# A change to a kernel

A Trainium2 kernel in raw Bass. Each change is traced through the code before it is run; then its result is given, and at the end why.

## The inputs

From the reference program:

~~~python
kernel_name = 'mk_macaron_d2_jaxref_r8_85de09'
~~~

The reference program's inputs, by name, type and shape:

~~~text
L0_attn_in_features: float32 [4, 512, 128]
L0_attn_q_proj_weight: float32 [128, 128]
L0_attn_k_proj_weight: float32 [128, 128]
L0_attn_v_proj_weight: float32 [128, 128]
L0_attn_o_proj_weight: float32 [128, 128]
L0_ffn_gate_w: float32 [16, 128]
L0_ffn_gate_bias: float32 [16]
L0_ffn_Wg: float32 [16, 64, 128]
L0_ffn_Wu: float32 [16, 64, 128]
L0_ffn_Wd: float32 [16, 128, 64]
L0_ffn_Ws_g: float32 [128, 128]
L0_ffn_Ws_u: float32 [128, 128]
L0_ffn_Ws_d: float32 [128, 128]
L1_attn_Wa: float32 [128, 128]
L1_attn_Wx: float32 [128, 128]
L1_attn_ba: float32 [128]
L1_attn_bx: float32 [128]
L1_attn_Lam: float32 [128]
L1_ffn_wg: float32 [128, 8]
L1_ffn_w1: float32 [8, 128, 512]
L1_ffn_b1: float32 [8, 512]
L1_ffn_w2: float32 [8, 512, 128]
L1_ffn_b2: float32 [8, 128]
~~~

## The kernel

This version passes the check below. Parts that the changes do not touch are left out, as marked.

~~~python
from contextlib import ExitStack
import concourse.bass as bass
from concourse import mybir
F32 = mybir.dt.float32
F32R = mybir.dt.float32r
BF16 = mybir.dt.bfloat16
U32 = mybir.dt.uint32
ALU = mybir.AluOpType
ACT = mybir.ActivationFunctionType
X = mybir.AxisListType.X
XY = mybir.AxisListType.XY
P = 128
B, S = 4, 512
TB = S // P
NT = B * TB
E0, I0, G0, TOPG, TOPK = 16, 64, 4, 2, 4
NH, DH = 16, 8
HG = NH // 4
E1, H1 = 8, 512
CAP = B * S // E1
HC = H1 // P
R_TOK, R_GATE, R_MEAN, R_RSTD, ROW = P, P + 1, P + 2, P + 3, P + 4
EPS = 1e-5
BIG = 1e30
C_ID, C_TRI, C_MASK, C_MG, C_NI8, C_E256, C_CQ, C_CK, C_KB, C_TOK = 0, 128, 256, 384, 416, 424, 432, 433, 434, 435
C_N = C_TOK + NT
# ... lines 27 to 32 stand in the diff
Q_UNITS = ([(0, 0, 4, P)] + [(1, h, 2, 2 * P) for h in (0, 2)] + [(2, h, 1, 3 * P) for h in range(4)] +
           [(3, h, 1, 4 * P) for h in range(4)])
K_UNITS = ([(0, h, 1, 4 * P) for h in range(4)] + [(1, h, 1, 3 * P) for h in range(4)] +
           [(2, h, 2, 2 * P) for h in (0, 2)] + [(3, 0, 4, P)])
UN = len(K_UNITS)
K_LAST = [max(n for n, u in enumerate(K_UNITS) if u[0] == k) for k in range(TB)]
def build(nc, x_in, wup, wdn, proj, w1, w2, vecs, bias0, b2, consts, out):
    ctx = ExitStack()
    with ctx:
        def sb(name, shape, dt=F32):
            return ctx.enter_context(nc.sbuf_tensor(name, shape, dt))
        def sem(name):
            return ctx.enter_context(nc.semaphore(name))
        xs = sb("xs", [P, NT, ROW])
        xn = sb("xn", [P, NT, P])
        stats = sb("stats", [P, 2, TB, 6])
        veps = sb("veps", [P, 2, TB])
        mhalf = sb("mhalf", [P, TB])
        xh = [sb(f"xh{i}", [P, S], F32R) for i in range(3)]
        xl = [sb(f"xl{i}", [P, S], F32R) for i in range(3)]
        cst = sb("cst", [P, C_N])
        identb = sb("identb", [P, P], BF16)
        maskb = sb("maskb", [P, P], BF16)
        trib = sb("trib", [P, P], BF16)
        onesb = sb("onesb", [P, P], BF16)
        mgb = sb("mgb", [P, 32], BF16)
        arena_f = sb("arena_f", [P, 8192])
        arena_r = sb("arena_r", [P, 8192], F32R)
        stage = arena_f[:, 0:4096]
        wuh = sb("wuh", [P, W_N], F32R)
        wul = sb("wul", [P, W_N], F32R)
        wds = sb("wds", [P, 9, P])
        pjh = sb("pjh", [P, PJ_N], F32R)
        pjl = sb("pjl", [P, PJ_N], F32R)
        w1h, w1l = arena_r[:, 0:4096], arena_r[:, 4096:8192]
        w2s = arena_f[:, 4096:8192].rearrange("p (c m) -> p c m", m=P)
        vec = sb("vec", [P, V_B1 + E1 * HC])
        b0s = sb("b0s", [P, E0])
# ... lines 71 to 91 left out
              for i in range(2)]
        mpad = [sb(f"mpad{i}", [P, TB, P]) for i in range(2)]
        pt = [arena_f[:, S * i:S * i + S] for i in range(8)]
        pair = sb("pair", [P, 2048])
        ots = [pair[:, S * i:S * i + S] for i in range(2)]
        orec = sb("orec", [P, TB, 4])
        oh_, ol_ = sb("oh_", [P, S], F32R), sb("ol_", [P, S], F32R)
        otok = [pair[:, 1024 + S * i:1024 + S * i + S].rearrange("p (t h c) -> p t h c", t=TB, h=NH) for i in range(2)]
        lg, ex, wt, we = (sb(n, [P, TB, E1]) for n in ("lg", "ex", "wt", "we"))
        t4 = sb("t4", [P, 7, TB])
        ohb = sb("ohb", [P, NT, E1], BF16)
        idx_s, idx_t = sb("idx_s", [P, NT], U32), sb("idx_t", [P, NT], U32)
        xd = sb("xd", [P, NT, ROW])
        xe = [sil[:, i, 0:CAP].rearrange("p (t d) -> p t d", d=P) for i in range(2)]
        dh, dl = ([x[i][:, 0:CAP] for i in range(2)] for x in (xh, xl))
        hT = [pair[:, 1024 * i:1024 * i + 1024].rearrange("p (c t) -> p c t", c=HC) for i in range(2)]
        eos = [act[:, i, 0:CAP].rearrange("p (t d) -> p t d", d=P) for i in range(2)]
        empty = sb("empty", [P, ROW])
        rr, ii = arena_f[:, 0:2048], arena_f[:, 2048:4096]
        xf = sb("xf", [P, B * S])
        aa = xn[:, :, :].rearrange("p t d -> p (t d)")
        c8, one = sb("c8", [P, 1]), sb("one", [P, 1])
        ps = ctx.enter_context(nc.psum_tensor("ps", [P, 8, 512], F32))
        GU = [ps[:, 2 * i:2 * i + 2, :] for i in range(2)]
        TRB = [ps[:, 4 + i, :] for i in range(2)]
        YB = ps[:, 6, :]
        MB = ps[:, 7, :]
        SL = [ps[:, i, :] for i in range(6)]
        disp = [nc.dram_tensor(f"disp{m}", (E1 * CAP, ROW), F32, kind="Internal").ap() for m in range(2)]
        x_mid = nc.dram_tensor("x_mid", (B * S, P), F32, kind="Internal").ap()
        tok_out = [x_mid, out]
        ident = cst[:, C_ID:C_ID + P]
# ... lines 124 to 129 stand in the diff
        presets = sem("presets")
        pool_own = sem("pool_own")
        w_hi, w_lo = sem("w_hi"), sem("w_lo")
        dve = sem("dve")
        ln_stat, ln_rstd, ln_xn = sem("ln_stat"), sem("ln_rstd"), sem("ln_xn")
        xt_hi, xt_lo = sem("xt_hi"), sem("xt_lo")
        misc, misc_free = sem("misc"), sem("misc_free")
        up_done, silu_done, mul_done, cw_done = sem("up_done"), sem("silu_done"), sem("mul_done"), sem("cw_done")
        tr_done, at_done, dn_done, y_read = sem("tr_done"), sem("at_done"), sem("dn_done"), sem("y_read")
        routed, sig_done = sem("routed"), sem("sig_done")
        p1_done, p2_done, pv_done = sem("p1_done"), sem("p2_done"), sem("pv_done")
        max_done, exp_done, tri_done, pv_read = sem("max_done"), sem("exp_done"), sem("tri_done"), sem("pv_read")
        kz_in = [sem(f"kz_in{i}") for i in range(3)]
        x_att = sem("x_att")
        o_hi, o_lo = sem("o_hi"), sem("o_lo")
        lg_sub, lg_exp = sem("lg_sub"), sem("lg_exp")
        oh_done, idx_done, scat = sem("oh_done"), sem("idx_done"), sem("scat")
        in_xd = [sem(f"in_xd{e}") for e in range(E1)]
        d_hi, up1, ha, hb, dn1, eo_done = (sem(n) for n in ("d_hi", "up1", "ha", "hb", "dn1", "eo_done"))
        eo_out = [sem(f"eo_out{i}") for i in range(2)]
        gat = [sem(f"gat{b}") for b in range(B)]
        eo_idx, xe_done, kept = sem("eo_idx"), sem("xe_done"), sem("kept")
        rg_mm, rg_sig, rg_a, rg_a2, rg_sq, rg_y = (sem(n) for n in ("rg_mm", "rg_sig", "rg_a", "rg_a2", "rg_sq", "rg_y"))
        lam_abs, lam_exp, lam_done = sem("lam_abs"), sem("lam_exp"), sem("lam_done")
        NG, NU, NF = B * HG, UN * B * HG, 3 * NT
        P_LAG, V_LAG = 14, 18
        STEPS = range(NU + V_LAG)
        side = {}
        def put(key, i, *op):
            side.setdefault((key, i), []).append(op)
        def front(key, i, st, b, steps):
            for n, name in steps:
# ... lines 162 to 164 left out
        front("pre", 0, ST_F0, 0, L0_FRONT)
        for b in range(1, B):
            front("f0", 3 * TB * (b - 1), ST_F0, b, L0_FRONT)
        for i in range(-30, NU + V_LAG + 20):
            for name, every, shift, count in (("S", UN * HG, -30, B), ("A", UN * HG, -26, B), ("T", UN * HG, -23, B),
# ... lines 170 to 173 left out
                if rest == 0 and 0 <= n < count:
                    if i < 0:
                        put("f0", NF + 2 + i // 2, name, ST_AT, n)
# ... lines 177 to 180 left out
        front("at", NU - 60, ST_F1, 0, [(3 * n, name) for n, (_, name) in enumerate(L0_FRONT)])
        for b in range(1, B):
            front("f1", 3 * TB * (b - 1), ST_F1, b, L0_FRONT)
# ... lines 184 to 194 left out
        for i, (name, b) in enumerate(RG_ORDER):
# ... lines 196 to 201 left out
        KEYS = [("pre", 11), ("f0", NF + 3), ("at", len(STEPS)), ("f1", NF + 3), ("m0", 8), ("rg", len(RG_ORDER)), ("m1", 0)]
# ... lines 203 to 206 left out
        for key, count in KEYS:
            for i in range(count):
# ... lines 209 to 218 left out
                if key in ("f0", "f1"):
                    if i < NF:
                        plan_pe.append(("up", int(key[1]), i))
# ... lines 222 to 226 left out
                    if 0 <= i - P_LAG < NU:
                        slots.append(("P2", i - P_LAG))
                        plan_pe.append(("P2", 0, i - P_LAG))
                    g, n = divmod(i - V_LAG, UN)
                    if i >= V_LAG and n in K_LAST:
                        plan_pe.append(("PV", 0, TB * g + K_LAST.index(n)))
            if key in ("m0", "m1"):
                for e in range(-1, E1 + 1):
                    if e + 1 < E1:
                        use("XT", int(key[1]), e + 1)
                    if 0 <= e < E1:
                        plan_pe.append(("U1", int(key[1]), e))
                    if e >= 1:
                        plan_pe.append(("D1", int(key[1]), e - 1))
        at = {op: i for i, op in enumerate(nmisc)}
        first_rg = at["T", ST_RG, 0]
        ln = {op: i for i, op in enumerate(norms)}
        part = {op: 2 if op[0] == ST_M0 else op[1] % 2 for op in norms}
        C_CASTS = 4 + 3
        PRESETS = 1 + 1 + 2 + 2 + 1
        hi_at = {op: i for i, op in enumerate(op for op in nmisc if op[0] in "TQK")}
        block = ctx.enter_context(nc.Block())
        def tile(st, b, j):
            return xn[:, TB * b + j, :]
        def sum_unit(j):
            return TB * (j // UN) + K_UNITS[j % UN][0]
        def router_tiles(st, b):
            return slice(TB * b, TB * b + TB)
        def router_step(st, b):
            return b if st == ST_M0 else B + b
        @block.sync
        def _(sp):
# ... lines 259 to 265 stand in the diff
            sp.dma_start(xs[:, TB:NT, 0:P], xv[:, TB:NT, :]).then_inc(in_xr, 16)
            sp.dma_start(b2s[:, :, :], b2.partition_broadcast(P)).then_inc(in_v, 16)
            sp.wait_ge(presets, PRESETS)
# ... lines 269 to 275 stand in the diff
                if g >= 3:
                    sp.wait_ge(p2_done, UN * (g - 2))
                for h in range(4):
                    r = slice(32 * h, 32 * h + 32)
                    sp.dma_start(kz[g % 3][r, h, :].bitcast(F32), krow[g % 2][r, :].bitcast(F32)).then_inc(kz_in[g % 3], 16)
            for g in range(NG):
                key_rows(g)
            sp.wait_ge(pv_done, TB * NG)
            sp.dma_start(stage, w1).then_inc(in_w1, 16)
            sp.dma_start(w2s, w2).then_inc(in_w2, 16)
            def by_token(dram, b):
                return dram[S * b:S * b + S, :].rearrange("(t p) d -> p t d", p=P)
            for m in range(2):
                for b in range(B):
                    if m == 0:
                        sp.wait_ge(y_read, NT + TB * (b + 1))
                    else:
                        sp.wait_ge(misc_free, at["YT", ST_RG, b] + 1)
                    sp.dma_start(by_token(tok_out[m], b), xs[:, TB * b:TB * b + TB, 0:P]).then_inc(kept, 16)
                for e in range(E1):
                    sp.wait_ge(scat, 16 * NT * (m + 1))
                    n = CAP // P
                    sp.dma_start(xd[:, n * e:n * e + n, :],
                                 disp[m][CAP * e:CAP * e + CAP, :].rearrange("(t p) d -> p t d", p=P)).then_inc(in_xd[e], 16)
                for i in range(2):
                    sp.wait_ge(eo_out[i], 16 * NT // 2 * (m + 1))
                if m == 0:
                    for b in range(B):
                        sp.dma_start(xs[:, TB * b:TB * b + TB, 0:P], by_token(x_mid, b)).then_inc(gat[b], 16)
            sp.wait_ge(kept, 16 * 2 * B)
        @block.gpsimd
        def _(pool):
# ... lines 308 to 356 left out
            def besides(key, i):
                for name, st, b in beside(key, i):
                    if name == "S":
                        power(st, b)
                    if name == "D":
                        dispatch(st, b)
                    if name == "E":
                        square(b)
            for key, count in KEYS:
                for i in range(count):
                    besides(key, i)
                    if key in ("f0", "f1") and i < NF:
                        weigh(int(key[1]), i)
                    if key == "at" and 0 <= i - P_LAG < NU:
                        diagonal(i - P_LAG)
                if key == "pre":
                    pool.memset(arena_r[:, 0:6144].bitcast(F32), 0.0).then_inc(presets, 1)
                    pool.memset(arena_f[:, 4096:8192], 0.0).then_inc(pool_own, 1)
                    for i in range(2):
                        pool.memset(mpad[i][:, :, :], 0.0).then_inc(presets, 1)
                    pool.wait_ge(pool_own, 3)
                    for i in range(2):
                        pool.memset(va[i][:, :, :, DH], 1.0).then_inc(presets, 1)
                    pool.memset(onesb[:, :], 1.0).then_inc(presets, 1)
                if key in ("m0", "m1"):
                    collect(int(key[1]))
        @block.scalar
        def _(sc):
            def split_hi(dst, src, wait, value):
                sc.wait_ge(wait, value)
                sc.copy(dst, src).then_inc(w_hi, 1)
            sc.wait_ge(in_c, 16)
# ... lines 389 to 395 stand in the diff
                rows_t = bank(("T", st, b))
                ins = sc.copy(xh[part[st, b]][:, :], rows_t)
                if st == ST_RG:
                    ins = sc.copy(xf[:, S * b:S * b + S], rows_t)
                ins.then_inc(xt_hi, 1)
            def scores(st, b):
                s = 0 if st == ST_F0 else 1
                sc.wait_ge(misc, at["R", st, b] + 1)
                if b or s:
                    sc.wait_ge(routed, B * s + b)
                sc.activation(sig[:, :], MB[:, 0:TB * E0], ACT.Sigmoid).then_inc(misc_free, 1)
            def silu(s, i):
                n = 3 * NT * s + i
                w = 512 if i % 3 < 2 else P
                sc.wait_ge(up_done, n + 1)
                if n >= 2:
                    sc.wait_ge(mul_done, n - 1)
                sc.activation(sil[:, n % 2, 0:w], GU[n % 2][:, 0, 0:w], ACT.Silu).then_inc(silu_done, 1)
            def evac(s, i):
                n = 3 * NT * s + i
                w = 512 if i % 3 < 2 else P
                sc.wait_ge(tr_done, n + 1)
                if n >= 2:
                    sc.wait_ge(dn_done, n - 1)
                sc.copy(actT[:, n % 2, 0:w], TRB[n % 2][:, 0:w]).then_inc(at_done, 1)
            def exp_unit(j):
                _, _, nh, w = K_UNITS[j % UN]
                k = slots.index(("P2", j))
                src = SL[k % 6].rearrange("p (h q) -> p h q", h=nh)[:, :, 0:w]
                sc.wait_ge(p2_done, j + 1)
                if j >= 8:
                    sc.wait_ge(pv_done, sum_unit(j - 8) + 1)
                sc.activation(pt[j % 8][:, 0:nh * w].rearrange("p (h q) -> p h q", h=nh), src, ACT.Exp,
                              scale=DH ** -0.5).then_inc(exp_done, 1)
            def besides(key, i):
                for name, st, n in beside(key, i):
                    op = (name, st, n)
                    if name == "T":
                        hi(st, n)
                    if name == "R":
                        scores(st, n)
                    if name == "V":
                        sc.wait_ge(misc, at[op] + 1)
                        if n == 0:
                            sc.wait_ge(presets, PRESETS)
                        if n >= 2:
                            sc.wait_ge(pv_done, TB * HG * (n - 1))
                        sc.copy(va[n % 2][:, :, :, 0:DH],
                                MB.rearrange("p (t h c) -> p t h c", h=NH, c=DH)).then_inc(misc_free, 1)
                    if name == "Q":
                        sc.wait_ge(misc, at[op] + 1)
                        sc.copy(qkh[:, :], MB).then_inc(xt_hi, 1)
                    if name == "K":
                        sc.wait_ge(misc, at[op] + 1)
                        sc.activation(qkh[:, :], MB, ACT.Identity, bias=cst[:, C_KB:C_KB + 1]).then_inc(xt_hi, 1)
                    if name == "FT":
                        sc.wait_ge(misc, at[op] + 1)
                        sc.copy(oh_[:, :], MB).then_inc(o_hi, 1)
                    if name == "m1":
                        bl = router_tiles(st, n)
                        w = bl.stop - bl.start
                        sc.wait_ge(lg_sub, router_step(st, n) + 1)
                        sc.activation(ex[:, 0:w, :], lg[:, 0:w, :], ACT.Exp).then_inc(lg_exp, 1)
                    if name == "G":
                        sc.wait_ge(rg_mm, n + 1)
                        for k, dst in ((0, rr), (1, ii)):
                            ins = sc.activation(dst[:, S * n:S * n + S], GU[n % 2][:, k, :], ACT.Sigmoid,
                                                bias=vec[:, V_BA + k:V_BA + k + 1])
                        ins.then_inc(rg_sig, 1)
                    if name == "E":
                        sl = slice(S * n, S * n + S)
                        if n == 0:
                            sc.wait_ge(lam_done, 1)
                            sc.wait_ge(rg_sig, B)
                            sc.wait_ge(misc, at["T", ST_RG, B - 1] + 1)
                        sc.activation(aa[:, sl], rr[:, sl], ACT.Exp, scale=c8[:, 0:1]).then_inc(rg_a, 1)
                    if name == "H":
                        sl = slice(S * n, S * n + S)
                        sc.wait_ge(rg_a2, n + 1)
                        sc.activation(rr[:, sl], rr[:, sl], ACT.Sqrt, bias=one[:, 0:1], scale=-1.0).then_inc(rg_sq, 1)
            def sums(g):
                sc.wait_ge(pv_done, TB * g + TB)
                if g >= 2:
                    sc.wait_ge(misc, at["OT", ST_AT, g - 2] + 1)
                sc.copy(ots[g % 2], YB).then_inc(pv_read, 1)
            def moe(m):
                def relu(e):
                    n = E1 * m + e
                    sc.wait_ge(up1, n + 1)
                    if n >= 2:
                        sc.wait_ge(dn1, n - 1)
                    for c in range(2):
                        ins = sc.activation(hT[e % 2][:, c, :], GU[e % 2][:, 0, CAP * c:CAP * c + CAP], ACT.Relu,
                                            bias=vec[:, V_B1 + HC * e + c:V_B1 + HC * e + c + 1])
                    ins.then_inc(ha, 1)
                for e in range(-1, E1):
                    if e + 1 < E1:
                        sc.wait_ge(misc, at["XT", m, e + 1] + 1)
                        sc.copy(dh[(e + 1) % 2][:, :], MB[:, 0:CAP]).then_inc(d_hi, 1)
                    if e >= 0:
                        relu(e)
# ... lines 497 to 507 stand in the diff
                    if key in ("f0", "f1"):
                        if i < NF:
                            silu(int(key[1]), i)
                        if 2 <= i < NF + 2:
                            evac(int(key[1]), i - 2)
                    if key == "at":
                        if 0 <= i - P_LAG < NU:
                            exp_unit(i - P_LAG)
                        if i >= V_LAG and (i - V_LAG) % UN == UN - 1:
                            sums((i - V_LAG) // UN)
                if key in ("m0", "m1"):
                    moe(int(key[1]))
        @block.vector
        def _(v):
            steps = [0]
            def did(ins):
                steps[0] += 1
                ins.then_inc(dve, 1)
            def settle():
                v.wait_ge(dve, steps[0])
            def link(ins):
                did(ins)
                settle()
            v.memset(one[:, :], 1.0).then_inc(c_cast, 1)
            v.memset(msk[:, :, E0:], 2.0 * BIG).then_inc(c_cast, 1)
            v.wait_ge(in_c, 16)
            v.tensor_copy(xs[:, :, R_TOK], cst[:, C_TOK:C_TOK + NT]).then_inc(c_cast, 1)
            def split_lo(dst, src, high, count):
                v.wait_ge(w_hi, count)
                v.tensor_tensor(dst, src, high.bitcast(F32), ALU.subtract).then_inc(w_lo, 1)
            def norm_stats(st, b):
# ... lines 539 to 555 left out
            def half_in(st, b):
                L = ln[st, b]
                v.wait_ge(ln_xn, L + 1)
                sl = slice(TB * b, TB * b + TB)
                did(v.scalar_tensor_tensor(xs[:, sl, 0:P], xn[:, sl, :], 0.5, xs[:, sl, 0:P], ALU.mult, ALU.add))
# ... lines 561 to 585 left out
            def group_scores(st, b):
                v.wait_ge(misc_free, at["R", st, b] + 1)
                link(v.tensor_tensor(sf.rearrange("p (t e) -> p t e", e=E0), sig[:, :].rearrange("p (t e) -> p t e", e=E0),
                                     b0s[:, :].unsqueeze(1).broadcast_to([P, TB, E0]), ALU.add))
# ... lines 590 to 606 left out
            def weights(st, b):
                nb = (0 if st == ST_F0 else B) + b
# ... lines 609 to 618 left out
            def mul(s, i):
                n = 3 * NT * s + i
                w = 512 if i % 3 < 2 else P
                v.wait_ge(silu_done, n + 1)
                if n >= 3:
                    v.wait_ge(tr_done, n - 2)
                v.tensor_tensor(act[:, n % 3, 0:w], sil[:, n % 2, 0:w], GU[n % 2][:, 1, 0:w], ALU.mult).then_inc(mul_done, 1)
            def add_y(s, t):
                v.wait_ge(dn_done, 3 * NT * s + 3 * t + 3)
                v.scalar_tensor_tensor(xs[:, t, 0:P], YB[:, 0:P], 0.5, xs[:, t, 0:P], ALU.mult, ALU.add).then_inc(y_read, 1)
            def max_unit(i):
                g, n = divmod(i, UN)
                q, h0, nh, w = Q_UNITS[n]
                src = SL[slots.index(("P1", i)) % 6].rearrange("p (h k) -> p h k", h=nh)[:, :, 0:w]
                v.wait_ge(p1_done, i + 1)
                if n == 0 and g >= 2:
                    v.wait_ge(misc, at["M", ST_AT, g - 2] + 1)
                dst = mpad[g % 2][:, q, :].rearrange("p (h c) -> p h c", h=4)[:, h0:h0 + nh, 24]
                v.tensor_reduce(dst, src, X, ALU.max, negate=True).then_inc(max_done, 1)
            def rows(name, g, dst, column):
                v.wait_ge(xt_hi, hi_at[name, ST_AT, g] + 1)
                v.scalar_tensor_tensor(dst, qkh[:, :].bitcast(F32), cst[:, column:column + 1], MB,
                                       ALU.mult, ALU.add).then_inc(misc_free, 1)
            def besides(key, i):
                for name, st, n in beside(key, i):
                    op = (name, st, n)
                    if name == "S":
                        if st == ST_F0 and n == 1:
                            v.wait_ge(in_xr, 16)
                        settle_xs(st, n)
                        norm_stats(st, n)
                    if name == "A":
# ... lines 651 to 657 stand in the diff
                    if name == "r1":
                        group_mask()
                    if name == "r2":
                        settle()
                        for t in range(TB):
                            did(v.max(best[:, t, :], msk[:, t, :]))
                    if name == "r3":
                        settle()
                        for t in range(TB):
                            did(v.match_replace(left[:, t, :], best[:, t, :], msk[:, t, :], -2.0 * BIG))
                    if name == "r4":
                        weights(st, n)
                    if name == "m1":
                        first_choice(st, n)
                    if name == "m2":
                        gates(st, n)
                    if name == "m3":
                        positions(st, n)
                    if name == "M":
                        v.wait_ge(misc, at[op] + 1)
                        if n >= 2:
                            v.wait_ge(p2_done, UN * (n - 1))
                        v.tensor_tensor(qaug[n % 2][:, :], qraw[n % 2][:, :].bitcast(F32), MB,
                                        ALU.add).then_inc(misc_free, 1)
                    if name == "Q":
                        if n >= 2:
                            v.wait_ge(p1_done, UN * (n - 1))
                        rows("Q", n, qraw[n % 2][:, :], C_CQ)
                    if name == "K":
                        if n >= 2:
                            v.wait_ge(kz_in[(n - 2) % 3], 64 * ((n - 2) // 3 + 1))
                        rows("K", n, krow[n % 2][:, :], C_CK)
# ... lines 690 to 718 left out
            def settle_xs(st, b):
                if st == ST_AT:
                    v.wait_ge(y_read, TB * (b + 1))
                if st == ST_F1:
# ... lines 723 to 782 left out
                        x = xd[:, CAP // P * e + t, :]
                        ins = v.scalar_tensor_tensor(eos[e % 2][:, t, :], TRB[e % 2][:, P * t:P * t + P],
                                                     x[:, R_GATE:R_MEAN], x[:, 0:P], ALU.mult, ALU.add)
                    ins.then_inc(eo_done, 1)
                def rows_in(e):
                    n = slice(CAP // P * e, CAP // P * (e + 1))
                    v.wait_ge(in_xd[e], 16 * (m + 1))
                    if E1 * m + e >= 2:
                        v.wait_ge(misc, at["XT", m - (e < 2), (e - 2) % E1] + 1)
                    for t in range(CAP // P):
                        x = xd[:, CAP // P * e + t, :]
                        ins = v.tensor_scalar(xe[e % 2][:, t, :], x[:, 0:P], x[:, R_MEAN:R_RSTD], x[:, R_RSTD:ROW],
                                              ALU.subtract, ALU.mult)
                    ins.then_inc(xe_done, 1)
                    v.tensor_copy(idx_t[:, n], xd[:, n, R_TOK]).then_inc(eo_idx, 1)
                    for t in range(CAP // P):
                        x = xd[:, CAP // P * e + t, :]
                        did(v.scalar_tensor_tensor(x[:, 0:P], b2s[:, e, :], x[:, R_GATE:R_MEAN], x[:, 0:P],
                                                   ALU.mult, ALU.add))
                rows_in(0)
                for e in range(-1, E1 + 2):
                    if e + 1 < E1:
                        v.wait_ge(d_hi, E1 * m + e + 2)
                        v.tensor_tensor(dl[(e + 1) % 2][:, :], MB[:, 0:CAP], dh[(e + 1) % 2][:, :].bitcast(F32),
                                        ALU.subtract).then_inc(misc_free, 1)
                    if e + 2 < E1:
                        rows_in(e + 2)
                    if e >= 2:
                        settle()
                        result(e - 2)
                    if 0 <= e < E1:
                        relu(e)
            neg, mag, u, r, z, z2, a, q8 = (sp_t[:, n:n + 1] for n in range(8))
            lam = vec[:, V_LAM:V_LAM + 1]
            def magnitude():
                v.wait_ge(in_v, 48)
                link(v.tensor_scalar(neg, lam, -1.0, None, ALU.mult))
                v.tensor_tensor(mag, lam, neg, ALU.max).then_inc(lam_abs, 1)
            def softplus():
                v.wait_ge(lam_exp, 1)
                link(v.tensor_scalar(r, u, 2.0, None, ALU.add))
                link(v.reciprocal(r, r))
                link(v.tensor_tensor(z, u, r, ALU.mult))
                link(v.tensor_tensor(z2, z, z, ALU.mult))
                link(v.tensor_scalar(a, z2, 1.0 / 17, 1.0 / 15, ALU.mult, ALU.add))
                for k in (13, 11, 9, 7, 5, 3, 1):
                    link(v.tensor_scalar(a, a, z2, 1.0 / k, ALU.mult, ALU.add))
                link(v.tensor_tensor(a, a, z, ALU.mult))
                link(v.tensor_scalar(q8, neg, 0.0, None, ALU.max))
                link(v.scalar_tensor_tensor(q8, a, 2.0, q8, ALU.mult, ALU.add))
                v.tensor_scalar(c8[:, :], q8, -8.0, None, ALU.mult).then_inc(lam_done, 1)
# ... lines 834 to 842 stand in the diff
                    mul(0, i - 9)
                besides("pre", i)
            for key, count in KEYS[1:]:
                for i in range(count):
# ... lines 847 to 858 stand in the diff
                        if i >= 3 and i % 3 == 2:
                            settle()
                            add_y(int(key[1]), i // 3 - 1)
                if key == "m0":
                    softplus()
                if key in ("m0", "m1"):
                    moe(int(key[1]))
        @block.tensor
        def _(pe):
            def three(dst, ah, al, bh, bl, start=True, stop=True):
                pe.matmul(dst, ah, bh, start=start, stop=False)
                pe.matmul(dst, al, bh, start=False, stop=False)
                return pe.matmul(dst, ah, bl, start=False, stop=stop)
            def free_bank(op):
                k = at[op]
                if k == first_rg:
                    pe.wait_ge(eo_done, E1)
                if k >= first_rg + 4 and op[0] != "XT":
                    pe.wait_ge(misc_free, k - 3)
                elif k:
                    pe.wait_ge(misc_free, k)
            def T(st, b):
                L = ln[st, b]
                free_bank(("T", st, b))
                pe.wait_ge(ln_xn, L + 1)
                for j in range(TB):
                    ins = pe.transpose(bank(("T", st, b))[:, P * j:P * j + P], tile(st, b, j), ident)
                ins.then_inc(misc, 1)
            def R(st, b):
                L = ln[st, b]
                free_bank(("R", st, b))
                for j in range(TB):
                    sl = slice(P * j, P * j + P)
                    ins = three(MB[:, E0 * j:E0 * j + E0], xh[part[st, b]][:, sl], xl[part[st, b]][:, sl],
                                wuh[:, W_GATE:W_N], wul[:, W_GATE:W_N])
                ins.then_inc(misc, 1)
            def up(s, i):
                st = ST_F1 if s else ST_F0
# ... lines 897 to 907 left out
                for h in range(2):
                    c = slice(W_UNIT[k] + w * h, W_UNIT[k] + w * h + w)
                    ins = three(GU[n % 2][:, h, 0:w], xh[part[st, b]][:, sl], xl[part[st, b]][:, sl], wuh[:, c], wul[:, c])
# ... lines 911 to 936 left out
            def V(st, b):
                free_bank(("V", st, b))
                for j in range(TB):
                    sl = slice(P * j, P * j + P)
                    ins = three(MB[:, sl], xh[part[st, b]][:, sl], xl[part[st, b]][:, sl], pjh[:, V_OFF:V_OFF + P], pjl[:, V_OFF:V_OFF + P])
                ins.then_inc(misc, 1)
            def QK(name, st, g):
# ... lines 944 to 946 left out
                three(MB, pjh[:, o:o + P], pjl[:, o:o + P], xh[part[st, b]][:, :], xl[part[st, b]][:, :]).then_inc(misc, 1)
# ... lines 948 to 988 left out
            def PV(_, i):
# ... lines 990 to 997 left out
                for n, (tile_, h0, nh, _) in enumerate(K_UNITS):
# ... lines 999 to 1016 left out
            def PO(st, b):
                free_bank(("PO", st, b))
                o = slice(O_OFF, O_OFF + P)
                for j in range(TB):
                    sl = slice(P * j, P * j + P)
                    ins = three(MB[:, sl], oh_[:, sl], ol_[:, sl], pjh[:, o], pjl[:, o])
                ins.then_inc(misc, 1)
            def R1(st, b):
# ... lines 1025 to 1027 left out
                pe.wait_ge(misc_free, at["T", st, tiles.stop // TB - 1] + 1)
                for t in range(tiles.start, tiles.stop):
                    n = part[st, t // TB]
                    sl = slice(P * (t % TB), P * (t % TB) + P)
                    o = E1 * (t - tiles.start)
                    ins = three(bank(("R1", st, b))[:, o:o + E1], xh[n][:, sl], xl[n][:, sl],
                                pjh[:, G_OFF:G_OFF + E1], pjl[:, G_OFF:G_OFF + E1])
                ins.then_inc(misc, 1)
            def C(st, b):
                free_bank(("C", st, b))
                pe.wait_ge(oh_done, router_step(st, b) + 1)
                tiles = router_tiles(st, b)
                w = tiles.stop - tiles.start
                sums = bank(("C", st, b))
                pe.matmul(sums[:, 0:w * E1], trib[:, :], ohb[:, tiles, :].rearrange("p t e -> p (t e)"),
                          start=True, stop=False)
                for t in range(tiles.stop - 1):
                    first = max(t + 1 - tiles.start, 0)
                    ins = pe.matmul(sums[:, first * E1:w * E1], onesb[:, :],
                                    ohb[:, t, :].unsqueeze(1).broadcast_to([P, w - first, E1]),
                                    start=False, stop=(t == tiles.stop - 2))
                ins.then_inc(misc, 1)
            def XT(m, e):
                free_bank(("XT", m, e))
                pe.wait_ge(xe_done, E1 * m + e + 1)
                for t in range(CAP // P):
                    ins = pe.transpose(MB[:, P * t:P * t + P], xe[e % 2][:, t, :], ident)
                ins.then_inc(misc, 1)
            def U1(m, e):
                n = E1 * m + e
                pe.wait_ge(misc_free, at["XT", m, e] + 1)
                if n >= 2:
# ... lines 1060 to 1066 stand in the diff
                                dh[e % 2][:, :], dl[e % 2][:, :])
                ins.then_inc(up1, 1)
            def D1(m, e):
                n = E1 * m + e
                pe.wait_ge(ha, n + 1)
                pe.wait_ge(hb, n + 1)
                if n >= 2:
                    pe.wait_ge(eo_done, n - 1)
                if n == 0:
                    pe.wait_ge(in_w2, 16)
                for t in range(CAP // P):
                    for c in range(HC):
                        ins = pe.matmul(TRB[e % 2][:, P * t:P * t + P], hT[e % 2][:, c, P * t:P * t + P],
                                        w2s[:, HC * e + c, :], start=(c == 0), stop=(c == HC - 1))
                ins.then_inc(dn1, 1)
            def G(st, b):
                pe.wait_ge(misc_free, at["T", ST_RG, b] + 1)
                if b >= 2:
                    pe.wait_ge(rg_sig, b - 1)
                for k, o in ((0, A_OFF), (1, X_OFF)):
                    ins = three(GU[b % 2][:, k, :], pjh[:, o:o + P], pjl[:, o:o + P], xh[part[st, b]][:, :], xl[part[st, b]][:, :])
                ins.then_inc(rg_mm, 1)
            def YT(st, b):
                free_bank(("YT", ST_RG, b))
                pe.wait_ge(rg_y, b + 1)
                for j in range(TB):
                    c = S * b + P * j
                    ins = pe.transpose(bank(("YT", st, b))[:, P * j:P * j + P], rr[:, c:c + P], ident)
                ins.then_inc(misc, 1)
            pe.wait_ge(in_c, 16)
            STEP = {"T": T, "R": R, "up": up, "tr": tr, "y": y, "V": V, "M": M, "P1": P1, "P2": P2, "PV": PV, "OT": OT,
                    "FT": FT, "PO": PO, "R1": R1, "C": C, "XT": XT, "U1": U1, "D1": D1, "G": G, "YT": YT}
            for name, st, n in plan_pe:
                if name == "R" and (st, n) == (ST_F0, 0):
# ... lines 1101 to 1108 stand in the diff
                    QK(name, st, n)
                else:
                    STEP[name](st, n)
def constants(np):
    c = np.zeros((P, C_N), np.float32)
    r = np.arange(P)
    c[:, C_ID:C_ID + P] = np.eye(P)
    c[:, C_TRI:C_TRI + P] = r[:, None] < r[None, :]
    c[:, C_MASK:C_MASK + P] = np.where(r[None, :] > r[:, None], -BIG, 0)
    e = np.arange(G0)
    m = np.stack([e[None, :] > e[:, None], e[None, :] < e[:, None]], 1)
    c[:, C_MG:C_MG + 2 * G0 * G0] = m.reshape(1, -1)
    c[:, C_NI8:C_NI8 + E1] = E1 - np.arange(E1)
    c[:, C_E256:C_E256 + E1] = CAP * np.arange(E1)
    q = r % 32
    c[:, C_CQ] = np.where(q // 8 == 1, -1, 0)
    c[:, C_CK] = np.where(q // 8 == 2, -1, 0) + (q == 24)
    c[:, C_KB] = q == 24
    c[:, C_TOK:C_N] = r[:, None] + P * np.arange(NT)
    return c
def kernel(**inputs):
    import numpy as np
    import concourse.bacc as bacc
    from concourse.bass_utils import run_bass_kernel_spmd as run
    a = {k: np.asarray(v) for k, v in inputs.items()}
    Wg, Wu = (a["L0_ffn_" + k].reshape(E0 * I0, P).T for k in ("Wg", "Wu"))
    half = E0 * I0 // 2
    wup = np.concatenate([Wg[:, :half], Wu[:, :half], Wg[:, half:], Wu[:, half:],
                          a["L0_ffn_Ws_g"].T, a["L0_ffn_Ws_u"].T, a["L0_ffn_gate_w"].T], 1)
    wdn = np.concatenate([a["L0_ffn_Wd"].transpose(0, 2, 1).reshape(E0 * I0, P), a["L0_ffn_Ws_d"].T], 0)
    wdn = wdn.reshape(9, P, P).transpose(1, 0, 2)
    def heads(w):
# ... lines 1141 to 1149 left out
    laid = dict(x_in=a["L0_attn_in_features"].reshape(B * S, P), wup=wup, wdn=wdn, proj=proj, w1=w1, w2=w2,
                vecs=vecs, bias0=a["L0_ffn_gate_bias"], b2=a["L1_ffn_b2"], consts=constants(np))
# ... lines 1152 to 1161 left out
~~~

## The check

Each version is built for the chip and then run in the instruction-level simulator with its race detector on. The run must end, and the outputs must be finite and agree with the reference within bounds. A version can fail by a data race, a semaphore race, a deadlock, NaN or inf, wrong values, a read of memory that it has not written, or a refusal by the build. The simulator fills memory that was never written with NaN and refuses most reads of bytes that still belong to an earlier tile. The race detector takes semaphore waits and drains, with what follows from them, as order. Queue order serves between TensorE's matmuls and transposes, except in the row-tile case below; on another engine it does not order a compute instruction's write after an earlier compute instruction's read, whatever the distance. It also counts as data races, when nothing orders them, two engines on one PSUM bank and 32-partition quadrant, reads included; two matmuls from different row tiles of one tiling mode into one bank and quadrant; and two Pool instructions in which different Q7 cores both read or both write the same 16 partitions, the cores being counted from each operand's start partition. A wait on an engine's compute instruction covers its earlier compute instructions. Most reads of SBUF or PSUM bytes last written under another tensor's name are refused, padding included.

## Change 1, to the kernel above

~~~diff
--- before.py
+++ after.py
@@ -27,6 +27,7 @@
 W_UNIT = (0, 1024, 2048)
 W_GATE = 2304
 W_N = 2320
+W_PARTS = ((2048, 2320), (0, 1024), (1024, 2048))
 Q_OFF, K_OFF, V_OFF, O_OFF, A_OFF, X_OFF, G_OFF, PJ_N = 0, 512, 1024, 1152, 1280, 1408, 1536, 1544
 V_LAM, V_BA, V_BX, V_B1 = 0, 1, 2, 3
 ST_F0, ST_AT, ST_F1, ST_M0, ST_RG, ST_M1 = range(6)
@@ -124,6 +125,7 @@
         def bank(op):
             return MB if at[op] < first_rg or op[0] == "XT" else ps[:, 7 - (at[op] - first_rg) % 4, :]
         in_c, in_x, in_w, in_p, in_v = (sem(n) for n in ("in_c", "in_x", "in_w", "in_p", "in_v"))
+        in_wup = [sem(f"in_wup{n}") for n in range(3)]
         in_w1, in_w2, in_xr = sem("in_w1"), sem("in_w2"), sem("in_xr")
         zeroed = sem("zeroed")
         c_cast = sem("c_cast")
@@ -259,7 +261,8 @@
             xv = x_in.rearrange("(t p) d -> p t d", p=P)
             sp.dma_start(xs[:, 0:TB, 0:P], xv[:, 0:TB, :]).then_inc(in_x, 16)
             sp.dma_start(cst[:, :], consts).then_inc(in_c, 16)
-            sp.dma_start(stage[:, 0:W_N], wup).then_inc(in_w, 16)
+            for n, (first, end) in enumerate(W_PARTS):
+                sp.dma_start(stage[:, first:end], wup[:, first:end]).then_inc(in_wup[n], 16)
             sp.dma_start(b0s[:, :], bias0.partition_broadcast(P)).then_inc(in_v, 16)
             sp.dma_start(vec[:, :], vecs).then_inc(in_v, 16)
             sp.dma_start(wds[:, :, :], wdn).then_inc(in_p, 16)
@@ -269,7 +272,7 @@
             for m in range(2):
                 sp.dma_start(disp[m].rearrange("(t p) d -> p t d", p=P),
                              empty[:, :].unsqueeze(1).broadcast_to([P, NT, ROW])).then_inc(zeroed, 16)
-            sp.wait_ge(w_lo, 1)
+            sp.wait_ge(w_lo, 3)
             sp.dma_start(stage[:, 0:PJ_N], proj).then_inc(in_w, 16)
             def key_rows(g):
                 sp.wait_ge(misc_free, at["K", ST_AT, g] + 1)
@@ -389,7 +392,8 @@
             for d, c in ((identb, C_ID), (maskb, C_MASK), (trib, C_TRI)):
                 sc.copy(d[:, :], cst[:, c:c + P]).then_inc(c_cast, 1)
             sc.copy(mgb[:, :], cst[:, C_MG:C_MG + 32]).then_inc(c_cast, 1)
-            split_hi(wuh[:, :], stage[:, 0:W_N], in_w, 16)
+            for n, (first, end) in enumerate(W_PARTS[:2]):
+                split_hi(wuh[:, first:end], stage[:, first:end], in_wup[n], 16)
             def hi(st, b):
                 L = ln[st, b]
                 sc.wait_ge(misc, at["T", st, b] + 1)
@@ -497,11 +501,14 @@
             for key, count in KEYS:
                 for i in range(count):
                     besides(key, i)
+                    if key == "pre" and i == 4:
+                        first, end = W_PARTS[2]
+                        split_hi(wuh[:, first:end], stage[:, first:end], in_wup[2], 16)
                     if key == "at" and i == 8:
                         sc.wait_ge(lam_abs, 1)
                         sc.activation(sp_t[:, 2:3], sp_t[:, 1:2], ACT.Exp, scale=-1.0).then_inc(lam_exp, 1)
                     if key == "f0" and i == 9:
-                        split_hi(pjh[:, :], stage[:, 0:PJ_N], in_w, 32)
+                        split_hi(pjh[:, :], stage[:, 0:PJ_N], in_w, 16)
                     if key == "f1" and i in (20, 23, 26, 29):
                         c = slice(1024 * (i // 3 - 6), 1024 * (i // 3 - 5))
                         split_hi(w1h[:, c], stage[:, c], in_w1, 16)
@@ -651,7 +658,7 @@
                         norm_apply(st, n)
                     if name == "T":
                         lo(st, n)
-                        if st in (ST_F0, ST_F1):
+                        if st in (ST_F0, ST_F1) and (st, n) != (ST_F0, 0):
                             half_in(st, n)
                     if name == "r0":
                         group_scores(st, n)
@@ -834,9 +841,10 @@
             v.wait_ge(in_x, 16)
             besides("pre", 0)
             besides("pre", 2)
-            besides("pre", 3)
-            split_lo(wul[:, :], stage[:, 0:W_N], wuh[:, :], 1)
-            magnitude()
+            for n, (first, end) in enumerate(W_PARTS):
+                split_lo(wul[:, first:end], stage[:, first:end], wuh[:, first:end], n + 1)
+                if n == 0:
+                    besides("pre", 3)
             v.wait_ge(c_cast, C_CASTS)
             for i in range(4, 11):
                 if i >= 9:
@@ -847,12 +855,15 @@
                     if key == "at" and i < NU:
                         max_unit(i)
                     besides(key, i)
+                    if key == "f0" and i == 2:
+                        half_in(ST_F0, 0)
+                        magnitude()
                     if key == "f0" and i == 11:
-                        split_lo(pjl[:, :], stage[:, 0:PJ_N], pjh[:, :], 2)
+                        split_lo(pjl[:, :], stage[:, 0:PJ_N], pjh[:, :], 4)
                     if key == "f1" and i in (21, 24, 27, 30):
                         n = i // 3 - 7
                         c = slice(1024 * n, 1024 * n + 1024)
-                        split_lo(w1l[:, c], stage[:, c], w1h[:, c], 3 + n)
+                        split_lo(w1l[:, c], stage[:, c], w1h[:, c], 5 + n)
                     if key in ("f0", "f1"):
                         if i < NF and (key, i) not in (("f0", 0), ("f0", 1)):
                             mul(int(key[1]), i)
@@ -1060,7 +1071,7 @@
                     pe.wait_ge(ha, n - 1)
                     pe.wait_ge(hb, n - 1)
                 if n == 0:
-                    pe.wait_ge(w_lo, 6)
+                    pe.wait_ge(w_lo, 8)
                 for c in range(HC):
                     o = slice(H1 * e + P * c, H1 * e + P * c + P)
                     ins = three(GU[e % 2][:, c // 2, CAP * (c % 2):CAP * (c % 2) + CAP], w1h[:, o], w1l[:, o],
@@ -1101,8 +1112,10 @@
                     pe.wait_ge(w_lo, 1)
                 if name == "y" and (st, n) == (0, 0):
                     pe.wait_ge(in_p, 16)
+                if name == "up" and st == 0 and n < 2:
+                    pe.wait_ge(w_lo, 2 + n)
                 if name == "V" and n == 0:
-                    pe.wait_ge(w_lo, 2)
+                    pe.wait_ge(w_lo, 4)
                     pe.wait_ge(c_cast, C_CASTS)
                     pe.wait_ge(presets, PRESETS)
                 if name in ("Q", "K"):
~~~

### Trace

1. Hunks in order.
- `W_PARTS` splits the 2320 columns of `wup` into (2048,2320), (0,1024), (1024,2048).
- Three semaphores `in_wup` are added.
- The single `wup` load becomes three, into `stage`; `in_w` no longer counts it.
- SP waits `w_lo` 3 before `proj` overwrites `stage`.
- ScalarE makes `wuh` parts 0 and 1 at the start.
- ScalarE makes part 2 after `besides("pre", 4)`, and the `pjh` split waits `in_w` 16.
- `half_in(ST_F0, 0)` leaves the "T" step.
- VectorE makes `wul` in three parts with `besides("pre", 3)` after part 0, and `magnitude()` is removed there.
- `half_in(ST_F0, 0)` and `magnitude()` go to f0, i == 2; the `w_hi` counts become 4 and 5+n.
- `U1` waits `w_lo` 8.
- PE gets waits 2+n for the first two `up` units, and "V" waits 4.

2. Do the parts cover the tensor? 272 + 1024 + 1024 = 2320, with ranges 0..1024, 1024..2048 and 2048..2320. No gap and no overlap. The largest end, 2320, lies inside the 4096 columns of `stage`. Each load has its own semaphore, so each wait for 16 means that load in full.

3. Counts of `w_hi`: wup gives 1, 2, 3, proj gives 4, w1 gives 5 to 8. VectorE waits n+1 = 1, 2, 3 for wup, 4 for proj, and 5+n for n = (21, 24, 27, 30)//3 - 7 = 0..3, so 5 to 8. All match. `w_lo` rises by one after each: 3, 4, 8. SP waits 3 before refilling `stage`; each lo split reads the same `stage` columns after its hi split, so both readers are done. `U1` at 8 and "V" at 4 match.

4. PE side. R for (ST_F0, 0) waits `w_lo` 1: part 0 holds 2304..2320, the gate columns, and its lo split waited on its hi. `up` 0 uses `W_UNIT[0]` = 0 with w = 512, h = 0 and 1, hence 0..1024 = part 1, wait 2. `up` 1 uses 1024..2048 = part 2, wait 3. `up` 2 begins at 2048, w = 128, up to 2304, part 0. The mapping of i to k is left out, but the widths `512 if i % 3 < 2 else P` agree with it. These waits suffice.

5. Does ScalarE's part 2, placed after `besides("pre", 4)`, close a cycle with VectorE? VectorE reaches its part 2 after pre 0, 2, part 0, pre 3 and part 1. The offsets in `L0_FRONT` are left out. Where T sits at 3 and R at 4: ScalarE's `hi` needs only `misc` from T, which needs `ln_xn` from VectorE's pre 2. VectorE's `lo` follows at pre 3; PE's R then has `misc_free` and `w_lo` 1. `scores` at pre 4 waits for R alone, as b and s are 0. Then `w_hi` 3 arrives. Where T sits at 4 instead, `hi` needs only the norm of pre 3, which also precedes VectorE's part 1. Neither arrangement blocks.

6. `in_w`: proj is now its only increment in the printed lines, so 16 for the `pjh` split is right.

7. The delayed `half_in(ST_F0, 0)`: it waits `ln_xn` and rewrites `xs` tiles 0..3. The first `add_y` comes at i = 5, t = 0, after a `settle()`, and `did` counts the `half_in` write. At i = 2 it is therefore ordered before that reader. Norm work on batch 1 uses other tiles.

8. The removed `magnitude()` carried `v.wait_ge(in_v, 48)`. What else leaned on that wait? `in_v` counts three loads: `b0s`, `vec` and `b2s`, 16 each. `vec` is read by `magnitude` itself, still after its wait. ScalarE's later reads of `vec` follow `lam_abs`, and `b2s` is read in moe, well after f0 i = 2. Those stay covered.

9. What of `b0s`? Its reader is `group_scores`, step r0:
`v.wait_ge(misc_free, at["R", st, b] + 1)` and then `tensor_tensor(sf..., sig..., b0s[:, :].unsqueeze(1)...)`. Those lines contain no `in_v` wait. `front("pre", 0, ST_F0, 0, L0_FRONT)` puts the front of batch 0 under key "pre", which VectorE walks through `besides("pre", ...)` for 0, 2, 3 and the loop 4..10. That all precedes f0, i = 2. Before the change, `magnitude()` stood ahead of that loop, so the wait for 48 covered `b0s`. Now r0 of batch 0 is issued before any printed `in_v` wait on VectorE.

10. Can another chain supply the order? The waits on VectorE before r0 are `in_c`, `in_x`, `w_hi` 1..3, `c_cast`, the LayerNorm semaphores, `xt_hi`, its own `dve` and `misc_free`. `w_hi` derives from `in_wup`, `c_cast` from `in_c` and local work, and `misc_free` from `scores`, which derives from `misc`. None derives from `in_v`. The `b0s` load is issued on SP after the wup loads, but the Trainium skill's DMA page says completion is not FIFO per issuing engine and that only the full semaphore count shows that the data landed. SP's own `wait_ge(presets, PRESETS)` does not involve `in_v` either. Bodies of the norm helpers, `lo` and parts of Pool are left out; nothing printed places an `in_v` wait there, and their work does not use these loads.

11. Correction of the reach of step 9: only the reads of batch 0 are exposed for certain. Batch 1 onward has r0 in f0, probably after i = 2, and is then covered. One uncovered read is enough. In simulated time the small `b0s` load will probably have landed well before r0, since several microseconds of norm, transpose, router matmul and splits lie between; so neither NaN nor wrong values is the likely symptom. The pair is still unordered for the race detector.

12. Weighing. The part table, the `w_hi` and `w_lo` numbers, the refill of `stage` and the PE waits hold. The fault is the DMA write of `b0s` against VectorE's read in `group_scores(ST_F0, 0)`, left without an order by moving `magnitude()` and its wait to f0, i = 2. It stands on every schedule unless a left-out line waits on `in_v`. The forecast is a data race on `b0s`.

Verdict before the run: it fails with a data race (chance of passing: 7 in 100).

### Result

The version failed with a data race.

~~~text
RaceCondition: Single-core race (core 0)
READ(b0s) without proper synchronization with prior op WRITE(b0s) that updates in_v to 16, but this READ only waited on in_v >= 0. The prior op is SDMA packets on HWDGE queue of SP (qSPDynamicHW) engines 0,1,2,3,4,5,6,7,8,9,10,11,12,13,14,15 (#5 on engine 0).
Prior Instruction I-57 :  SP DMACopy out=[dt.float32@b0s_set:[[16, 128], [1, 16]]] in=[dt.float32@in_bias0_set:[[0, 128], [1, 16]]] queue=qSPDynamicHW mode=Copy oob_is_err=True cce_op=AluOpType.bypass single_packet=False ant_dge_precooked=True  update:S[in_v]+=16
Current Instruction I-2584 : DVE TensorTensor wait:S[misc_free]>=2 out=[dt.float32@sfc_set:[[64, 128], [1, 64]]] in=[dt.float32@sig_set:[[64, 128], [1, 64]], dt.float32@b0s_set:[[16, 128], [0, 4], [1, 16]]] op=AluOpType.add  update:S[dve]++1
~~~

## Trying a fix

Steps 8 to 12 found this fault: I-57 writes `b0s` and raises `in_v`, while I-2584, `group_scores(ST_F0, 0)`, waits only `misc_free` 2. VectorE needs `in_v` 48 before its pre loop; a lower count could come from the other two loads.

~~~diff
--- before.py
+++ after.py
@@ -847,4 +847,5 @@
                     besides("pre", 3)
             v.wait_ge(c_cast, C_CASTS)
+            v.wait_ge(in_v, 48)
             for i in range(4, 11):
                 if i >= 9:
~~~

Count 48 needs all three loads, so `b0s` has landed before any r0. SP issues them before its `presets` wait, and `magnitude()` waited for the same count near this point before the change, so no deadlock is expected. `magnitude()` and `half_in` stay at f0, i == 2. The remaining risk is a later fault around the moved `half_in` or the split weights, partly in left-out lines; it looks small. Chance of passing: 88 in 100.

The patched version passed the check.

The run confirms that the wait for 48 before the loop orders every r0 after the `b0s` load, and that no other fault shows; the patched version was not run on a chip. It cures the fault. r0 of batch 0 also waits for `vec` and `b2s`, which it does not read, as it did before the change, because the three loads share `in_v`. "a lower count could come from the other two loads" holds only up to 32; 33 to 47 would still mean an unfinished load.

## Why change 1 failed

The deciding rule is that a reader must be ordered after the load, as by a wait for the load's full semaphore count or for something that follows from it. It comes from the Trainium skill's DMA page. Before the change, the wait inside `magnitude()`, ahead of `for i in range(4, 11)`, protected the batch 0 read.

A chip has no order here either, so a late load could give stale bias values. How often that would happen was not measured; the version was not run on a chip.

The trace in hindsight. Step 9 decided it, and step 10, which found no other chain, holds for this read although it rested on left-out helper bodies. Step 5 rested on assumed `L0_FRONT` offsets and step 4 on a left-out mapping from i to k. The patched version keeps the split loads, their `w_hi` and `w_lo` counts and the later `half_in(ST_F0, 0)`, which supports steps 2 to 7 in the simulator. Step 11's view that the load has probably landed by then remains unmeasured.

To carry over. When a helper that contains a semaphore wait is moved later on an engine, list every access between its old and new place that relied on that wait, including accesses to other buffers counted by the same semaphore.
